# A change to a kernel

A Trainium2 kernel in raw Bass. Each change is traced through the code before it is run; then its result is given, and at the end why.

## The inputs

From the reference program:

~~~python
kernel_name = 'mk_dlrm_tower_d1_rec_r8_07d3df'
~~~

The reference program's inputs, by name, type and shape:

~~~text
dense_ctx: float32 [512, 16]
ids: int32 [512, 27]
tbl_0: float32 [1250, 128]
tbl_1: float32 [125000, 128]
tbl_2: float32 [1000, 128]
tbl_3: float32 [1000, 128]
tbl_4: float32 [12500, 128]
tbl_5: float32 [1250, 128]
tbl_6: float32 [1250, 128]
tbl_7: float32 [1250, 128]
tbl_8: float32 [12500, 128]
tbl_9: float32 [1250, 128]
tbl_10: float32 [1250, 128]
tbl_11: float32 [12500, 128]
tbl_12: float32 [1000, 128]
tbl_13: float32 [1250, 128]
tbl_14: float32 [12500, 128]
tbl_15: float32 [12500, 128]
tbl_16: float32 [1000, 128]
tbl_17: float32 [1000, 128]
tbl_18: float32 [12500, 128]
tbl_19: float32 [1000, 128]
tbl_20: float32 [12500, 128]
tbl_21: float32 [12500, 128]
tbl_22: float32 [1250, 128]
tbl_23: float32 [1250, 128]
tbl_24: float32 [1000, 128]
tbl_25: float32 [1000, 128]
tbl_26: float32 [1250, 128]
W_top1: float32 [367, 512]
b_top1: float32 [512]
W_top2: float32 [512, 256]
b_top2: float32 [256]
W_top3: float32 [256, 1]
~~~

## The kernel

This version passes the check below.

~~~python
import concourse.bass as bass
import concourse.mybir as mybir
from contextlib import ExitStack
F32 = mybir.dt.float32
F32R = mybir.dt.float32r
I32 = mybir.dt.int32
I16 = mybir.dt.int16
ALU = mybir.AluOpType
ACT = mybir.ActivationFunctionType
P = 128
BATCH, D, DENSE = 512, 128, 16
H1, H2 = 512, 256
ROWS = [1250, 125000, 1000, 1000, 12500, 1250, 1250, 1250, 12500, 1250, 1250, 12500, 1000, 1250,
        12500, 12500, 1000, 1000, 12500, 1000, 12500, 12500, 1250, 1250, 1000, 1000, 1250]
NF = len(ROWS)
BLOCKS = BATCH // P
TP = P
NS = 12
SMALL = ([f for f in range(NF) if ROWS[f] == 1000] + [f for f in range(NF) if ROWS[f] == 1250])[:NS]
BIG = [f for f in range(NF) if f not in SMALL]
ORDER = BIG + SMALL[-1:] + SMALL[:-1]
NB = len(BIG)
SLOT = [ORDER.index(f) for f in SMALL]
COLS = [slice(0, BATCH)] * (NS - 1) + [slice(2 * P, BATCH)]
WIDTH = [cols.stop - cols.start for cols in COLS]
CHUNKS = [-(-ROWS[f] // TP) for f in SMALL]
MAXCH = max(CHUNKS)
PIECES = [[(0, 2), (2, 4), (4, CHUNKS[t])] if t == 0 else [(0, CHUNKS[t])] for t in range(NS)]
PIECE0 = [sum(len(p) for p in PIECES[:t]) for t in range(NS)]
HI_OF = [[PIECE0[t] + 1 + [first <= ch < end for first, end in PIECES[t]].index(True) for ch in range(CHUNKS[t])]
         for t in range(NS)]
RUN = 4
RUNS = [[(r, min(r + RUN, b)) for a, b in PIECES[t] for r in range(a, b, RUN)] for t in range(NS)]
RUNS_DONE = [sum(len(runs) for runs in RUNS[:t + 1]) for t in range(NS)]
RUN_OF = [n for n, run in enumerate(run for t in range(NS) for run in RUNS[t]) for _ in range(*run)]
KINDS = sorted(set(CHUNKS))
DONE = [sum(CHUNKS[:t + 1]) for t in range(NS)]
BYACT = [1, 2] * (NS // 2)
ACT_HOTS = [sum(BYACT[:t]) for t in range(NS)]
DVE_HOTS = [sum(CHUNKS[:t]) - ACT_HOTS[t] for t in range(NS)]
LO = 2
LOS = [[(a, min(a + LO, CHUNKS[t])) for a in range(0, CHUNKS[t], LO)] for t in range(NS)]
LOS_DONE = [sum(len(los) for los in LOS[:t]) for t in range(NS)]
LOWAT = [[min(a + 1, CHUNKS[t] - BYACT[t] - 1) for a, _ in LOS[t]] for t in range(NS)]
RAWS, SPLITS, HOTS, EBANKS = 4, 3, 16, 3
GROUP = 4
GATHERED = [NB + 1] * 2 + [NB] * 2
GROUPS = [[list(range(q, min(q + GROUP, GATHERED[c]))) for q in range(0, GATHERED[c], GROUP)]
          for c in range(BLOCKS)]
NG = len(GROUPS[0])
BEFORE = {2: (0, 0), 4: (0, 1), 5: (0, 2), 7: (0, 3), 8: (1, 0), 9: (1, 1), 10: (1, 2)}
LAST = NS - 1
EMB_USES = ([use for t in range(LAST) for use in ([BEFORE[t]] if t in BEFORE else []) + [t]]
            + [(1, 3), (2, 0), LAST, (2, 1), "z0", (2, 2), "z1", (2, 3), (3, 0), "z2", (3, 1), (3, 2), (3, 3), "z3"])
DVE_COPIES = [(2, NG - 1), (3, NG - 1)]
USE = {what: n for n, what in enumerate(EMB_USES)}
BLOCK_USES = [USE[LAST - 1] + 1, USE[1, NG - 1] + 1] + [max(USE[c, NG - 1], USE[LAST]) + 1 for c in (2, 3)]
ND = NF - 1
FOLDS = ND // 2
NPAIR = FOLDS * NF
ZW = NPAIR + DENSE
KCH = [(k, min(P, ZW - k)) for k in range(0, ZW, P)]
LANES = 32
QUADS = P // LANES
GCOLS = LANES // 2 * ND
def pair_rows():
    rows = []
    for k in range(FOLDS):
        for p in range(NF):
            a, b = (p, k + 1) if p <= k else (NF - 1 - p, NF - 1 - k)
            i, j = sorted((ORDER[a], ORDER[b]))
            rows.append(j * (j - 1) // 2 + i)
    return rows + list(range(NPAIR, ZW))
def build(nc, ids, small_ids, small_tables, tables, dense, w1, b1, w2, b2, w3, out):
    ctx = ExitStack()
    with ctx:
        def sb(name, shape, dt=F32):
            return ctx.enter_context(nc.sbuf_tensor(name, shape, dt))
        def ps(name, shape):
            return ctx.enter_context(nc.psum_tensor(name, shape, F32))
        def sem(name):
            return ctx.enter_context(nc.semaphore(name))
        idx = sb("idx", [P, BLOCKS, NF], I32)
        sids = sb("sids", [TP, RAWS, BATCH], I16)
        raw = sb("raw", [TP, RAWS, MAXCH * D])
        hi = sb("hi", [TP, SPLITS, MAXCH * D], F32R)
        lo = sb("lo", [TP, SPLITS, MAXCH * D], F32R)
        hot = sb("hot", [TP, HOTS, BATCH], F32R)
        square = sb("square", [TP, 2, BATCH])
        negrow = sb("negrow", [TP, len(KINDS), MAXCH])
        rowid = sb("rowid", [TP, len(KINDS), MAXCH])
        ident = sb("ident", [P, P])
        upper = sb("upper", [P, FOLDS, NF])
        got = sb("got", [P, BLOCKS, NB + 1, D])
        et = sb("et", [P, BATCH, NF])
        dots = sb("dots", [P, ND, LANES])
        z = sb("z", [P, BLOCKS, ZW])
        zt = sb("zt", [P, len(KCH), P])
        h1t = sb("h1t", [P, H1 // P, P])
        h2t = sb("h2t", [P, H2 // P, P])
        y = sb("y", [1, P, BLOCKS])
        w1s = sb("w1s", [P, len(KCH), H1])
        w2s = sb("w2s", [P, H1 // P, H2])
        w3s = sb("w3s", [P, H2 // P])
        b1s = sb("b1s", [P, H1 // P])
        b2s = sb("b2s", [P, H2 // P])
        emb = [ps(f"emb{i}", [P, BATCH]) for i in range(EBANKS)]
        gram = ps("gram", [P, 2, 512])
        hid = [ps(f"hid{i}", [P, 2, 256]) for i in range(2)]
        tail = ps("tail", [P, 512])
        hid2 = [tail[:, 0:P], hid[0][:, 0, P:2 * P]]
        def group_views(c, g):
            slots = GROUPS[c][g]
            return (et[:, c * P:(c + 1) * P, slots[0]:slots[-1] + 1],
                    emb[USE[c, g] % EBANKS][:, 0:len(slots) * P].rearrange("p (q b) -> p b q", b=P))
        def uses_copied(engine, uses):
            by_dve = sum(what in DVE_COPIES for what in EMB_USES[:uses])
            zs = sum(isinstance(what, str) for what in EMB_USES[:uses])
            engine.wait_ge(emb_copied, uses - by_dve - zs)
            if by_dve:
                engine.wait_ge(emb_copied_dve, by_dve)
            if zs:
                engine.wait_ge(zt_copied, 2 * zs)
        def z_lines(c):
            return z[:, c, 0:NPAIR].rearrange("p (k i) -> p k i", i=NF)
        idx_in = sem("idx_in")
        table_in = [sem(f"table_in{n}") for n in range(sum(len(p) for p in PIECES))]
        sids_in = [sem(f"sids_in{t}") for t in range(NS)]
        dense_in = sem("dense_in")
        w1_in, w2_in, vec_in = sem("w1_in"), sem("w2_in"), sem("vec_in")
        filled, consts, rows_made = sem("filled"), sem("consts"), sem("rows_made")
        gram_cleared = sem("gram_cleared")
        hi_made, lo_made = sem("hi_made"), sem("lo_made")
        hot_made, act_hot_made, runs_used = sem("hot_made"), sem("act_hot_made"), sem("runs_used")
        squared, warmed = sem("squared"), sem("warmed")
        emb_full, emb_copied, emb_copied_dve = sem("emb_full"), sem("emb_copied"), sem("emb_copied_dve")
        gathered = [[sem(f"gathered{c}_{g}") for g in range(NG)] for c in range(BLOCKS)]
        gram_full, dots_made = sem("gram_full"), sem("dots_made")
        folded, z_made = sem("folded"), sem("z_made")
        zt_full, zt_copied = sem("zt_full"), sem("zt_copied")
        h1_full, h1_made = sem("h1_full"), sem("h1_made")
        h2_full, h2_made, h2_high_made = sem("h2_full"), sem("h2_made"), sem("h2_high_made")
        y_full, y_copied, y_out = sem("y_full"), sem("y_copied"), sem("y_out")
        block = ctx.enter_context(nc.Block())
        @block.sync
        def _(sp):
            sp.dma_start(idx[:, :, :], ids.rearrange("(p c) f -> p c f", c=BLOCKS)).then_inc(idx_in, 16)
            for t in range(NS):
                if t >= RAWS:
                    sp.wait_ge(runs_used, RUNS_DONE[t - RAWS])
                sp.dma_start(sids[:, t % RAWS, :], small_ids[t, :].partition_broadcast(TP)).then_inc(sids_in[t], 16)
                for n, (a, b) in enumerate(PIECES[t]):
                    sp.dma_start(raw[:, t % RAWS, a * D:b * D],
                                 small_tables[t][:, a * D:b * D]
                                 ).then_inc(table_in[PIECE0[t] + n], 16)
                if t == RAWS:
                    sp.dma_start(z[:, :, NPAIR:ZW], dense.rearrange("(p c) d -> p c d", c=BLOCKS)).then_inc(dense_in, 16)
                    sp.dma_start(w1s[:, :, :], w1.rearrange("(n p) m -> p n m", p=P)).then_inc(w1_in, 16)
                    sp.dma_start(w2s[:, :, :], w2.rearrange("(k p) m -> p k m", p=P)).then_inc(w2_in, 16)
                    sp.dma_start(w3s[:, :], w3).then_inc(vec_in, 16)
                    sp.dma_start(b1s[:, :], b1).then_inc(vec_in, 16)
                    sp.dma_start(b2s[:, :], b2).then_inc(vec_in, 16)
            sp.wait_ge(y_copied, BLOCKS)
            sp.dma_start(out.rearrange("b o -> o b"), y[:, :, :].rearrange("o p c -> o (p c)")).then_inc(y_out, 16)
            sp.wait_ge(y_out, 16)
        @block.gpsimd
        def _(pool):
            for n, ch in enumerate(KINDS):
                nc.gpsimd.iota(rowid[:, n, 0:ch], pattern=[[1, ch]], base=0, channel_multiplier=ch,
                               allow_small_or_imprecise_dtypes=True).then_inc(rows_made, 1)
                nc.gpsimd.iota(negrow[:, n, 0:ch], pattern=[[-1, ch]], base=0, channel_multiplier=-ch,
                               allow_small_or_imprecise_dtypes=True).then_inc(rows_made, 1)
            nc.gpsimd.memset(ident[:, :], 0.0).then_inc(filled, 1)
            nc.gpsimd.memset(upper[:, :, :], 0.0).then_inc(filled, 1)
            pool.wait_ge(filled, 2)
            nc.gpsimd.affine_select(out=ident[:, :], in_=ident[:, :], compare_op=ALU.not_equal, fill=1.0,
                                    base=0, pattern=[[-1, P]], channel_multiplier=1).then_inc(consts, 1)
            nc.gpsimd.affine_select(out=upper[:, :, :], in_=upper[:, :, :], compare_op=ALU.is_ge, fill=1.0,
                                    base=0, pattern=[[1, FOLDS], [-1, NF]], channel_multiplier=0).then_inc(consts, 1)
            pool.wait_ge(idx_in, 16)
            for c in range(BLOCKS):
                for g, slots in enumerate(GROUPS[c]):
                    for q in slots:
                        pool.indirect_dma_start(got[:, c, q, :], None, tables[ORDER[q]][:, :],
                                                bass.IndirectOffsetOnAxis(idx[:, c, ORDER[q]:ORDER[q] + 1], 0)
                                                ).then_inc(gathered[c][g], 16)
        @block.scalar
        def _(act):
            def split_high(t):
                if t >= SPLITS:
                    act.wait_ge(runs_used, RUNS_DONE[t - SPLITS])
                for n, (a, b) in enumerate(PIECES[t]):
                    act.wait_ge(table_in[PIECE0[t] + n], 16)
                    nc.scalar.activation(hi[:, t % SPLITS, a * D:b * D], raw[:, t % RAWS, a * D:b * D],
                                         ACT.Copy).then_inc(hi_made, 1)
            def copy_small(t):
                act.wait_ge(runs_used, RUNS_DONE[t])
                nc.scalar.activation(et[:, COLS[t], SLOT[t]], emb[USE[t] % EBANKS][:, 0:WIDTH[t]], ACT.Copy).then_inc(emb_copied, 1)
            def copy_group(c, g):
                act.wait_ge(emb_full, c * NG + g + 1)
                nc.scalar.activation(*group_views(c, g), ACT.Copy).then_inc(emb_copied, 1)
            def one_hots(t):
                act.wait_ge(sids_in[t], 16)
                for i in range(BYACT[t]):
                    ch, m = CHUNKS[t] - BYACT[t] + i, ACT_HOTS[t] + i
                    if m == 0:
                        act.wait_ge(warmed, 1)
                    if m >= 2:
                        act.wait_ge(act_hot_made, m - 1)
                    nc.scalar.activation(square[:, m % 2, 0:WIDTH[t]], sids[:, t % RAWS, COLS[t]], ACT.Square,
                                         bias=negrow[:, KINDS.index(CHUNKS[t]), ch:ch + 1]
                                         ).then_inc(squared, 1)
                for i in range(BYACT[t]):
                    n, m = DONE[t] - BYACT[t] + i, ACT_HOTS[t] + i
                    act.wait_ge(squared, m + 1)
                    if n >= HOTS:
                        act.wait_ge(runs_used, RUN_OF[n - HOTS] + 1)
                    nc.scalar.activation(hot[:, n % HOTS, 0:WIDTH[t]], square[:, m % 2, 0:WIDTH[t]], ACT.Relu,
                                         bias=1.0, scale=-1.0).then_inc(act_hot_made, 1)
            def fold_first(c):
                act.wait_ge(dots_made, 2 * c + 1)
                nc.scalar.activation(z_lines(c), dots[:, 0:FOLDS, 0:NF], ACT.Copy).then_inc(folded, 1)
            def relu_1(c, half):
                act.wait_ge(h1_full, 2 * c + half + 1)
                for i in range(2):
                    m = 2 * half + i
                    last = nc.scalar.activation(h1t[:, m, :], hid[half][:, i, 0:P], ACT.Relu,
                                                bias=b1s[:, m:m + 1])
                last.then_inc(h1_made, 1)
            def relu_2(c):
                act.wait_ge(h2_full, 2 * c + 1)
                nc.scalar.activation(h2t[:, 0, :], hid2[0], ACT.Relu, bias=b2s[:, 0:1]).then_inc(h2_made, 1)
            act.wait_ge(rows_made, 2 * len(KINDS))
            nc.scalar.activation(square[:, 0, 0:1], negrow[:, 0, 0:1], ACT.Square).then_inc(warmed, 1)
            split_high(0)
            one_hots(0)
            for t in range(LAST):
                split_high(t + 1)
                one_hots(t + 1)
                if t in BEFORE:
                    copy_group(*BEFORE[t])
                copy_small(t)
            act.wait_ge(vec_in, 48)
            copy_group(1, 3)
            copy_group(2, 0)
            fold_first(0)
            copy_small(LAST)
            copy_group(2, 1)
            relu_1(0, 0)
            relu_1(0, 1)
            fold_first(1)
            relu_2(0)
            copy_group(2, 2)
            relu_1(1, 0)
            relu_1(1, 1)
            relu_2(1)
            fold_first(2)
            copy_group(3, 0)
            copy_group(3, 1)
            relu_1(2, 0)
            copy_group(3, 2)
            relu_1(2, 1)
            relu_2(2)
            fold_first(3)
            relu_1(3, 0)
            relu_1(3, 1)
            relu_2(3)
        @block.vector
        def _(dve):
            nc.vector.memset(gram[:, :, :], 0.0).then_inc(gram_cleared, 1)
            dve.wait_ge(rows_made, 2 * len(KINDS))
            for t in range(NS):
                dve.wait_ge(sids_in[t], 16)
                for ch in range(CHUNKS[t] - BYACT[t]):
                    for n, (a, b) in enumerate(LOS[t]):
                        if ch == LOWAT[t][n]:
                            dve.wait_ge(hi_made, HI_OF[t][a])
                            nc.vector.tensor_tensor(
                                lo[:, t % SPLITS, a * D:b * D], raw[:, t % RAWS, a * D:b * D],
                                hi[:, t % SPLITS, a * D:b * D].bitcast(F32), ALU.subtract).then_inc(lo_made, 1)
                    n = DONE[t] - CHUNKS[t] + ch
                    if n >= HOTS:
                        dve.wait_ge(runs_used, RUN_OF[n - HOTS] + 1)
                    nc.vector.tensor_scalar(hot[:, n % HOTS, 0:WIDTH[t]], sids[:, t % RAWS, COLS[t]],
                                            rowid[:, KINDS.index(CHUNKS[t]), ch:ch + 1], None,
                                            ALU.is_equal).then_inc(hot_made, 1)
            def relu_2_high(c):
                dve.wait_ge(h2_full, 2 * c + 2)
                nc.vector.tensor_scalar(h2t[:, 1, :], hid2[1], b2s[:, 1:2], 0.0, ALU.add, ALU.max
                                        ).then_inc(h2_high_made, 1)
            def copy_last_group(c):
                dve.wait_ge(emb_full, (c + 1) * NG)
                nc.vector.tensor_copy(*group_views(c, NG - 1)).then_inc(emb_copied_dve, 1)
            def copy_y(c):
                dve.wait_ge(y_full, c + 1)
                nc.vector.tensor_copy(y[:, :, c], tail[0:1, H2:H2 + P]).then_inc(y_copied, 1)
            def make_z(c):
                dve.wait_ge(gram_full, c + 1)
                if c:
                    dve.wait_ge(z_made, c)
                    dve.wait_ge(folded, c)
                for a, b in ((0, FOLDS), (FOLDS, ND)):
                    nc.vector.transpose(
                        dots[:, a:b, :].rearrange("p j (h g) -> p j h g", h=2),
                        gram[:, :, 0:GCOLS].rearrange("p h (g j) -> p j h g", j=ND)[:, a:b]
                    ).then_inc(dots_made, 1)
                dve.wait_ge(dots_made, 2 * c + 2)
                dve.wait_ge(folded, c + 1)
                nc.vector.copy_predicated(z_lines(c), upper[:, :, :].bitcast(I32),
                                          dots[:, ND - 1:FOLDS - 1:-1, NF - 1::-1]).then_inc(z_made, 1)
            def copy_zt(c):
                dve.wait_ge(zt_full, c + 1)
                zbank = emb[USE[f"z{c}"] % EBANKS]
                full = len(KCH) - 1
                nc.vector.tensor_copy(zt[:, 0:full, :].rearrange("p n b -> p (n b)"),
                                      zbank[:, 0:full * P]).then_inc(zt_copied, 1)
                nc.vector.tensor_copy(zt[0:KCH[-1][1], full, :],
                                      zbank[0:KCH[-1][1], full * P:(full + 1) * P]).then_inc(zt_copied, 1)
            dve.wait_ge(consts, 2)
            dve.wait_ge(vec_in, 48)
            make_z(0)
            copy_zt(0)
            make_z(1)
            relu_2_high(0)
            copy_zt(1)
            copy_last_group(2)
            copy_y(0)
            relu_2_high(1)
            make_z(2)
            copy_y(1)
            copy_zt(2)
            copy_last_group(3)
            relu_2_high(2)
            make_z(3)
            copy_y(2)
            copy_zt(3)
            relu_2_high(3)
            copy_y(3)
        @block.tensor
        def _(pe):
            def look_up_run(t, run):
                a, b = RUNS[t][run]
                bank = emb[USE[t] % EBANKS][:, 0:WIDTH[t]]
                if run == 0 and USE[t] >= EBANKS:
                    uses_copied(pe, USE[t] - EBANKS + 1)
                pe.wait_ge(hi_made, HI_OF[t][a])
                for ch in range(a, b):
                    act_ch = ch - (CHUNKS[t] - BYACT[t])
                    if act_ch < 0:
                        pe.wait_ge(hot_made, DVE_HOTS[t] + ch + 1)
                    else:
                        pe.wait_ge(act_hot_made, ACT_HOTS[t] + act_ch + 1)
                    nc.tensor.matmul(bank, hi[:, t % SPLITS, ch * D:(ch + 1) * D],
                                     hot[:, (DONE[t] - CHUNKS[t] + ch) % HOTS, 0:WIDTH[t]],
                                     start=(ch == 0), stop=False)
                pe.wait_ge(lo_made, LOS_DONE[t] + -(-b // LO))
                for ch in range(a, b):
                    last = nc.tensor.matmul(bank, lo[:, t % SPLITS, ch * D:(ch + 1) * D],
                                            hot[:, (DONE[t] - CHUNKS[t] + ch) % HOTS, 0:WIDTH[t]],
                                            start=False, stop=(ch == CHUNKS[t] - 1))
                last.then_inc(runs_used, 1)
            def transpose_group(c, g):
                n = USE[c, g]
                pe.wait_ge(gathered[c][g], 16 * len(GROUPS[c][g]))
                if n >= EBANKS:
                    uses_copied(pe, n - EBANKS + 1)
                for i, q in enumerate(GROUPS[c][g]):
                    last = nc.tensor.transpose(emb[n % EBANKS][:, i * P:(i + 1) * P], got[:, c, q, :],
                                               ident[:, :])
                last.then_inc(emb_full, 1)
            def some_dots(c, quarter):
                if quarter == 0:
                    uses_copied(pe, BLOCK_USES[c])
                    if c:
                        pe.wait_ge(dots_made, 2 * c)
                for g in range(quarter * LANES // 4, (quarter + 1) * LANES // 4):
                    for s in range(QUADS):
                        b = c * P + s * LANES + g
                        last = nc.tensor.matmul(
                            gram[s * LANES:s * LANES + ND, g // 16, g % 16 * ND:(g % 16 + 1) * ND],
                            et[:, b, 0:ND], et[:, b, 1:NF], start=True, stop=True)
                if quarter == 3:
                    last.then_inc(gram_full, 1)
            def transpose_z(c):
                if c == 0:
                    pe.wait_ge(dense_in, 16)
                pe.wait_ge(z_made, c + 1)
                n = USE[f"z{c}"]
                zbank = emb[n % EBANKS]
                uses_copied(pe, n - EBANKS + 1)
                for n, (k, rows) in enumerate(KCH):
                    last = nc.tensor.transpose(zbank[0:rows, n * P:(n + 1) * P], z[:, c, k:k + rows],
                                               ident[:, :])
                last.then_inc(zt_full, 1)
            def layer_1(c, half):
                if c:
                    pe.wait_ge(h1_made, 2 * (c - 1) + half + 1)
                    if half == 0:
                        pe.wait_ge(h2_high_made, c)
                for i in range(2):
                    m = 2 * half + i
                    for n, (k, rows) in enumerate(KCH):
                        if m == 0 and n != 1:
                            pe.wait_ge(zt_copied, 2 * c + (n > 0) + 1)
                        last = nc.tensor.matmul(hid[half][:, i, 0:P], w1s[0:rows, n, m * P:(m + 1) * P],
                                                zt[0:rows, n, :], start=(n == 0), stop=(n == len(KCH) - 1))
                last.then_inc(h1_full, 1)
            def layer_2(c, half):
                if c and half == 0:
                    pe.wait_ge(y_copied, c)
                pe.wait_ge(h1_made, 2 * c + half + 1)
                for m in range(H2 // P):
                    for k in range(2 * half, 2 * half + 2):
                        last = nc.tensor.matmul(hid2[m], w2s[:, k, m * P:(m + 1) * P], h1t[:, k, :],
                                                start=(k == 0), stop=(k == H1 // P - 1))
                    if half == 1:
                        last.then_inc(h2_full, 1)
            def layer_3(c):
                for k in range(H2 // P):
                    pe.wait_ge((h2_made, h2_high_made)[k], c + 1)
                    last = nc.tensor.matmul(tail[0:1, H2:H2 + P], w3s[:, k:k + 1], h2t[:, k, :],
                                            start=(k == 0), stop=(k == H2 // P - 1))
                last.then_inc(y_full, 1)
            pe.wait_ge(consts, 2)
            for t in range(LAST):
                if t in BEFORE:
                    transpose_group(*BEFORE[t])
                for run in range(len(RUNS[t])):
                    look_up_run(t, run)
            pe.wait_ge(gram_cleared, 1)
            look_up_run(LAST, 0)
            some_dots(0, 0)
            look_up_run(LAST, 1)
            some_dots(0, 1)
            transpose_group(1, 3)
            some_dots(0, 2)
            transpose_group(2, 0)
            some_dots(0, 3)
            look_up_run(LAST, 2)
            transpose_group(2, 1)
            pe.wait_ge(w1_in, 16)
            pe.wait_ge(w2_in, 16)
            pe.wait_ge(vec_in, 48)
            some_dots(1, 0)
            transpose_z(0)
            some_dots(1, 1)
            layer_1(0, 0)
            some_dots(1, 2)
            layer_1(0, 1)
            some_dots(1, 3)
            layer_2(0, 0)
            layer_2(0, 1)
            transpose_group(2, 2)
            transpose_z(1)
            transpose_group(2, 3)
            layer_1(1, 0)
            layer_3(0)
            some_dots(2, 0)
            layer_1(1, 1)
            some_dots(2, 1)
            layer_2(1, 0)
            some_dots(2, 2)
            layer_2(1, 1)
            some_dots(2, 3)
            layer_3(1)
            transpose_group(3, 0)
            transpose_z(2)
            transpose_group(3, 1)
            layer_1(2, 0)
            transpose_group(3, 2)
            layer_1(2, 1)
            transpose_group(3, 3)
            layer_2(2, 0)
            some_dots(3, 0)
            some_dots(3, 1)
            layer_2(2, 1)
            some_dots(3, 2)
            some_dots(3, 3)
            layer_3(2)
            transpose_z(3)
            layer_1(3, 0)
            layer_1(3, 1)
            layer_2(3, 0)
            layer_2(3, 1)
            layer_3(3)
def kernel(**inputs):
    import numpy as np
    import concourse.bacc as bacc
    from concourse.bass_utils import run_bass_kernel_spmd
    def padded(a, rows):
        out = np.zeros((rows,) + a.shape[1:], a.dtype)
        out[:len(a)] = a
        return out
    given = {name: np.asarray(a) for name, a in inputs.items()}
    ids = given["ids"]
    arrays = {
        "ids": ids,
        "small_ids": ids.reshape(P, BLOCKS, NF).transpose(2, 1, 0).reshape(NF, BATCH)[SMALL].astype(np.int16),
        "dense": given["dense_ctx"],
        "w1": padded(given["W_top1"][pair_rows()], len(KCH) * P),
        "b1": given["b_top1"].reshape(H1 // P, P).T,
        "w2": given["W_top2"],
        "b2": given["b_top2"].reshape(H2 // P, P).T,
        "w3": given["W_top3"].reshape(H2 // P, P).T,
    }
    for f in ORDER[:GATHERED[0]]:
        arrays[f"tbl_{f}"] = given[f"tbl_{f}"]
    for t, f in enumerate(SMALL):
        arrays[f"small_{t}"] = padded(given[f"tbl_{f}"], CHUNKS[t] * TP).reshape(TP, CHUNKS[t] * D)
    arrays = {f"in_{k}": np.ascontiguousarray(a) for k, a in arrays.items()}
    nc = bacc.Bacc("TRN2", target_bir_lowering=False, num_devices=1)
    aps = {name[3:]: nc.dram_tensor(name, a.shape, mybir.dt.from_np(a.dtype), kind="ExternalInput").ap()
           for name, a in arrays.items()}
    out = nc.dram_tensor("out_y", (BATCH, 1), F32, kind="ExternalOutput").ap()
    tables = {f: aps.pop(f"tbl_{f}") for f in ORDER[:GATHERED[0]]}
    small_tables = [aps.pop(f"small_{t}") for t in range(NS)]
    build(nc, tables=tables, small_tables=small_tables, out=out, **aps)
    return run_bass_kernel_spmd(nc, [arrays], core_ids=[0]).results[0]["out_y"]
~~~

## The check

Each version is built for the chip and then run in the instruction-level simulator with its race detector on. The run must end, and the outputs must be finite and agree with the reference within bounds. A version can fail by a data race, a semaphore race, a deadlock, NaN or inf, wrong values, a read of memory that it has not written, or a refusal by the build. The simulator fills memory that was never written with NaN and refuses most reads of bytes that still belong to an earlier tile.

## Change 1, to the kernel above

~~~diff
--- before.py
+++ after.py
@@ -21,7 +21,7 @@
 ORDER = BIG + SMALL[-1:] + SMALL[:-1]
 NB = len(BIG)
 SLOT = [ORDER.index(f) for f in SMALL]
-COLS = [slice(0, BATCH)] * (NS - 1) + [slice(2 * P, BATCH)]
+COLS = [slice(0, BATCH)] * (NS - 1) + [slice(P, BATCH)]
 WIDTH = [cols.stop - cols.start for cols in COLS]
 CHUNKS = [-(-ROWS[f] // TP) for f in SMALL]
 MAXCH = max(CHUNKS)
@@ -44,17 +44,17 @@
 LOWAT = [[min(a + 1, CHUNKS[t] - BYACT[t] - 1) for a, _ in LOS[t]] for t in range(NS)]
 RAWS, SPLITS, HOTS, EBANKS = 4, 3, 16, 3
 GROUP = 4
-GATHERED = [NB + 1] * 2 + [NB] * 2
+GATHERED = [NB + 1] + [NB] * 3
 GROUPS = [[list(range(q, min(q + GROUP, GATHERED[c]))) for q in range(0, GATHERED[c], GROUP)]
           for c in range(BLOCKS)]
 NG = len(GROUPS[0])
 BEFORE = {2: (0, 0), 4: (0, 1), 5: (0, 2), 7: (0, 3), 8: (1, 0), 9: (1, 1), 10: (1, 2)}
 LAST = NS - 1
 EMB_USES = ([use for t in range(LAST) for use in ([BEFORE[t]] if t in BEFORE else []) + [t]]
-            + [(1, 3), (2, 0), LAST, (2, 1), "z0", (2, 2), "z1", (2, 3), (3, 0), "z2", (3, 1), (3, 2), (3, 3), "z3"])
+            + [(1, 3), (2, 0), (2, 1), "z0", (2, 2), "z1", (2, 3), (3, 0), (3, 1), "z2", (3, 2), (3, 3), "z3"])
 DVE_COPIES = [(2, NG - 1), (3, NG - 1)]
 USE = {what: n for n, what in enumerate(EMB_USES)}
-BLOCK_USES = [USE[LAST - 1] + 1, USE[1, NG - 1] + 1] + [max(USE[c, NG - 1], USE[LAST]) + 1 for c in (2, 3)]
+BLOCK_USES = [USE[LAST - 1] + 1] + [USE[c, NG - 1] + 1 for c in range(1, BLOCKS)]
 ND = NF - 1
 FOLDS = ND // 2
 NPAIR = FOLDS * NF
@@ -113,6 +113,11 @@
             slots = GROUPS[c][g]
             return (et[:, c * P:(c + 1) * P, slots[0]:slots[-1] + 1],
                     emb[USE[c, g] % EBANKS][:, 0:len(slots) * P].rearrange("p (q b) -> p b q", b=P))
+        def zt_views(c, n):
+            rows = KCH[n][1]
+            return zt[0:rows, n, :], emb[USE[f"z{c}"] % EBANKS][0:rows, n * P:(n + 1) * P]
+        def look_up_bank(t):
+            return hid[1][:, :, :].rearrange("p i m -> p (i m)")[:, 0:WIDTH[t]] if t == LAST else emb[USE[t] % EBANKS][:, :]
         def uses_copied(engine, uses):
             by_dve = sum(what in DVE_COPIES for what in EMB_USES[:uses])
             zs = sum(isinstance(what, str) for what in EMB_USES[:uses])
@@ -121,6 +126,7 @@
                 engine.wait_ge(emb_copied_dve, by_dve)
             if zs:
                 engine.wait_ge(zt_copied, 2 * zs)
+                engine.wait_ge(zt_mid_copied, zs)
         def z_lines(c):
             return z[:, c, 0:NPAIR].rearrange("p (k i) -> p k i", i=NF)
         idx_in = sem("idx_in")
@@ -134,10 +140,11 @@
         hot_made, act_hot_made, runs_used = sem("hot_made"), sem("act_hot_made"), sem("runs_used")
         squared, warmed = sem("squared"), sem("warmed")
         emb_full, emb_copied, emb_copied_dve = sem("emb_full"), sem("emb_copied"), sem("emb_copied_dve")
+        last_copied = sem("last_copied")
         gathered = [[sem(f"gathered{c}_{g}") for g in range(NG)] for c in range(BLOCKS)]
         gram_full, dots_made = sem("gram_full"), sem("dots_made")
         folded, z_made = sem("folded"), sem("z_made")
-        zt_full, zt_copied = sem("zt_full"), sem("zt_copied")
+        zt_full, zt_copied, zt_mid_copied = sem("zt_full"), sem("zt_copied"), sem("zt_mid_copied")
         h1_full, h1_made = sem("h1_full"), sem("h1_made")
         h2_full, h2_made, h2_high_made = sem("h2_full"), sem("h2_made"), sem("h2_high_made")
         y_full, y_copied, y_out = sem("y_full"), sem("y_copied"), sem("y_out")
@@ -195,7 +202,8 @@
                                          ACT.Copy).then_inc(hi_made, 1)
             def copy_small(t):
                 act.wait_ge(runs_used, RUNS_DONE[t])
-                nc.scalar.activation(et[:, COLS[t], SLOT[t]], emb[USE[t] % EBANKS][:, 0:WIDTH[t]], ACT.Copy).then_inc(emb_copied, 1)
+                nc.scalar.activation(et[:, COLS[t], SLOT[t]], look_up_bank(t), ACT.Copy
+                                     ).then_inc(last_copied if t == LAST else emb_copied, 1)
             def copy_group(c, g):
                 act.wait_ge(emb_full, c * NG + g + 1)
                 nc.scalar.activation(*group_views(c, g), ACT.Copy).then_inc(emb_copied, 1)
@@ -220,6 +228,10 @@
             def fold_first(c):
                 act.wait_ge(dots_made, 2 * c + 1)
                 nc.scalar.activation(z_lines(c), dots[:, 0:FOLDS, 0:NF], ACT.Copy).then_inc(folded, 1)
+            def copy_zt_ends(c):
+                for n in (0, 2):
+                    act.wait_ge(zt_full, len(KCH) * c + n + 1)
+                    nc.scalar.activation(*zt_views(c, n), ACT.Copy).then_inc(zt_copied, 1)
             def relu_1(c, half):
                 act.wait_ge(h1_full, 2 * c + half + 1)
                 for i in range(2):
@@ -243,25 +255,29 @@
             act.wait_ge(vec_in, 48)
             copy_group(1, 3)
             copy_group(2, 0)
+            copy_small(LAST)
             fold_first(0)
-            copy_small(LAST)
             copy_group(2, 1)
+            copy_zt_ends(0)
             relu_1(0, 0)
             relu_1(0, 1)
             fold_first(1)
             relu_2(0)
             copy_group(2, 2)
+            copy_zt_ends(1)
             relu_1(1, 0)
             relu_1(1, 1)
+            fold_first(2)
             relu_2(1)
-            fold_first(2)
             copy_group(3, 0)
+            copy_zt_ends(2)
             copy_group(3, 1)
             relu_1(2, 0)
             copy_group(3, 2)
             relu_1(2, 1)
+            fold_first(3)
             relu_2(2)
-            fold_first(3)
+            copy_zt_ends(3)
             relu_1(3, 0)
             relu_1(3, 1)
             relu_2(3)
@@ -308,40 +324,35 @@
                 dve.wait_ge(folded, c + 1)
                 nc.vector.copy_predicated(z_lines(c), upper[:, :, :].bitcast(I32),
                                           dots[:, ND - 1:FOLDS - 1:-1, NF - 1::-1]).then_inc(z_made, 1)
-            def copy_zt(c):
-                dve.wait_ge(zt_full, c + 1)
-                zbank = emb[USE[f"z{c}"] % EBANKS]
-                full = len(KCH) - 1
-                nc.vector.tensor_copy(zt[:, 0:full, :].rearrange("p n b -> p (n b)"),
-                                      zbank[:, 0:full * P]).then_inc(zt_copied, 1)
-                nc.vector.tensor_copy(zt[0:KCH[-1][1], full, :],
-                                      zbank[0:KCH[-1][1], full * P:(full + 1) * P]).then_inc(zt_copied, 1)
+            def copy_zt_middle(c):
+                dve.wait_ge(zt_full, len(KCH) * c + 2)
+                nc.vector.tensor_copy(*zt_views(c, 1)).then_inc(zt_mid_copied, 1)
             dve.wait_ge(consts, 2)
             dve.wait_ge(vec_in, 48)
             make_z(0)
-            copy_zt(0)
+            copy_zt_middle(0)
             make_z(1)
             relu_2_high(0)
-            copy_zt(1)
+            copy_zt_middle(1)
             copy_last_group(2)
             copy_y(0)
+            make_z(2)
             relu_2_high(1)
-            make_z(2)
+            copy_zt_middle(2)
             copy_y(1)
-            copy_zt(2)
             copy_last_group(3)
+            make_z(3)
             relu_2_high(2)
-            make_z(3)
+            copy_zt_middle(3)
             copy_y(2)
-            copy_zt(3)
             relu_2_high(3)
             copy_y(3)
         @block.tensor
         def _(pe):
             def look_up_run(t, run):
                 a, b = RUNS[t][run]
-                bank = emb[USE[t] % EBANKS][:, 0:WIDTH[t]]
-                if run == 0 and USE[t] >= EBANKS:
+                bank = look_up_bank(t)
+                if run == 0 and t < LAST and USE[t] >= EBANKS:
                     uses_copied(pe, USE[t] - EBANKS + 1)
                 pe.wait_ge(hi_made, HI_OF[t][a])
                 for ch in range(a, b):
@@ -371,6 +382,8 @@
             def some_dots(c, quarter):
                 if quarter == 0:
                     uses_copied(pe, BLOCK_USES[c])
+                    if c == 1:
+                        pe.wait_ge(last_copied, 1)
                     if c:
                         pe.wait_ge(dots_made, 2 * c)
                 for g in range(quarter * LANES // 4, (quarter + 1) * LANES // 4):
@@ -389,22 +402,24 @@
                 zbank = emb[n % EBANKS]
                 uses_copied(pe, n - EBANKS + 1)
                 for n, (k, rows) in enumerate(KCH):
-                    last = nc.tensor.transpose(zbank[0:rows, n * P:(n + 1) * P], z[:, c, k:k + rows],
-                                               ident[:, :])
-                last.then_inc(zt_full, 1)
-            def layer_1(c, half):
-                if c:
+                    nc.tensor.transpose(zbank[0:rows, n * P:(n + 1) * P], z[:, c, k:k + rows],
+                                        ident[:, :]).then_inc(zt_full, 1)
+            def layer_1_part(c, m):
+                half, i = divmod(m, 2)
+                if c and i == 0:
                     pe.wait_ge(h1_made, 2 * (c - 1) + half + 1)
                     if half == 0:
                         pe.wait_ge(h2_high_made, c)
-                for i in range(2):
-                    m = 2 * half + i
-                    for n, (k, rows) in enumerate(KCH):
-                        if m == 0 and n != 1:
-                            pe.wait_ge(zt_copied, 2 * c + (n > 0) + 1)
-                        last = nc.tensor.matmul(hid[half][:, i, 0:P], w1s[0:rows, n, m * P:(m + 1) * P],
-                                                zt[0:rows, n, :], start=(n == 0), stop=(n == len(KCH) - 1))
-                last.then_inc(h1_full, 1)
+                for n, (k, rows) in enumerate(KCH):
+                    if m == 0:
+                        pe.wait_ge(*((zt_copied, 2 * c + 1), (zt_mid_copied, c + 1), (zt_copied, 2 * c + 2))[n])
+                    last = nc.tensor.matmul(hid[half][:, i, 0:P], w1s[0:rows, n, m * P:(m + 1) * P],
+                                            zt[0:rows, n, :], start=(n == 0), stop=(n == len(KCH) - 1))
+                if i == 1:
+                    last.then_inc(h1_full, 1)
+            def layer_1(c, half):
+                layer_1_part(c, 2 * half)
+                layer_1_part(c, 2 * half + 1)
             def layer_2(c, half):
                 if c and half == 0:
                     pe.wait_ge(y_copied, c)
@@ -435,8 +450,8 @@
             transpose_group(1, 3)
             some_dots(0, 2)
             transpose_group(2, 0)
+            look_up_run(LAST, 2)
             some_dots(0, 3)
-            look_up_run(LAST, 2)
             transpose_group(2, 1)
             pe.wait_ge(w1_in, 16)
             pe.wait_ge(w2_in, 16)
@@ -452,32 +467,31 @@
             layer_2(0, 1)
             transpose_group(2, 2)
             transpose_z(1)
+            layer_3(0)
             transpose_group(2, 3)
             layer_1(1, 0)
-            layer_3(0)
             some_dots(2, 0)
-            layer_1(1, 1)
+            layer_1_part(1, 2)
             some_dots(2, 1)
+            layer_1_part(1, 3)
+            some_dots(2, 2)
             layer_2(1, 0)
-            some_dots(2, 2)
+            some_dots(2, 3)
             layer_2(1, 1)
-            some_dots(2, 3)
+            transpose_group(3, 0)
+            transpose_group(3, 1)
+            transpose_z(2)
             layer_3(1)
-            transpose_group(3, 0)
-            transpose_z(2)
-            transpose_group(3, 1)
+            transpose_group(3, 2)
             layer_1(2, 0)
-            transpose_group(3, 2)
+            transpose_group(3, 3)
             layer_1(2, 1)
-            transpose_group(3, 3)
+            for quarter in range(4):
+                some_dots(3, quarter)
             layer_2(2, 0)
-            some_dots(3, 0)
-            some_dots(3, 1)
             layer_2(2, 1)
-            some_dots(3, 2)
-            some_dots(3, 3)
+            transpose_z(3)
             layer_3(2)
-            transpose_z(3)
             layer_1(3, 0)
             layer_1(3, 1)
             layer_2(3, 0)
~~~

### Trace

1. The diff, in order.
- `COLS` last entry becomes `slice(P, BATCH)`, so `WIDTH[11]` goes from 256 to 384.
- `GATHERED` becomes [16, 15, 15, 15].
- `EMB_USES` loses `LAST`, and `z2` moves after `(3, 1)`. `BLOCK_USES` is rewritten.
- New helpers `zt_views` and `look_up_bank` appear; table `LAST` now accumulates in `hid[1]`.
- New semaphores: `last_copied`, `zt_mid_copied`.
- `copy_zt` on VectorE is replaced by `copy_zt_ends` (ScalarE, n = 0 and 2) and `copy_zt_middle` (VectorE, n = 1).
- `transpose_z` increments `zt_full` once per transpose, three per block.
- `layer_1` is split into parts. `some_dots(1, 0)` waits for `last_copied`.
- ScalarE, VectorE and TensorE orders are shuffled.

2. Constants. `SMALL` holds eight tables of 1000 rows and four of 1250, so `CHUNKS` is 8×8 then 4×10, and `NB` = 15. `SLOT[11]` = 15. Group (0,3) holds slots 12–15; (1,3), (2,3) and (3,3) hold 12–14. Is column 15 complete? Block 0 gets it from the gather, blocks 1–3 from the look-up of columns 128–511. `tables` holds `ORDER[:16]`, enough for q = 15.

3. Use numbers: t10 = 17, (1,3) = 18, (2,0) = 19, (2,1) = 20, z0 = 21, (2,2) = 22, z1 = 23, (2,3) = 24, (3,0) = 25, (3,1) = 26, z2 = 27, (3,2) = 28, (3,3) = 29, z3 = 30. `BLOCK_USES` = [18, 19, 25, 30]. `USE[LAST]` no longer exists. `look_up_run` guards it with `t < LAST`, and `look_up_bank` takes the `hid[1]` branch at t = 11. No KeyError follows. TensorE issues emb uses in exactly this order.

4. `hid[1]` as look-up bank. Its 384 fp32 columns are 1536 bytes inside one 2 KiB bank. Could `layer_1(0, 1)` overwrite it before ScalarE copies it? `some_dots(1, 0)` waits `last_copied` ≥ 1 and comes earlier on TensorE, so the write is held. No other group opens in `hid[1]` between the three runs. `copy_small(LAST)` waits for `RUNS_DONE[11]` and writes `et` columns 128–511, while block 0's dots read columns 0–127. The new bank is clean.

5. Copy counts. `some_dots(3, 0)` calls `uses_copied(30)`: two VectorE copies and three z uses give `emb_copied` ≥ 25. ScalarE makes 11 small copies and 14 group copies on that semaphore, 25 in all, and `LAST` goes to `last_copied`. `zt_copied` ≥ 6 and `zt_mid_copied` ≥ 3 are reached after block 2. For z2, `uses_copied(25)` needs `emb_copied` ≥ 22, `emb_copied_dve` ≥ 1, `zt_copied` ≥ 4 and `zt_mid_copied` ≥ 2, all produced before ScalarE blocks in `copy_zt_ends(2)`.

6. Deadlock, middle trip. ScalarE stops in `fold_first(2)` for `dots_made` ≥ 5. VectorE's `make_z(2)` needs `gram_full` ≥ 3, from `some_dots(2, 3)`. Before that TensorE runs `layer_2(1, 0)`, needing `y_copied` ≥ 1 and `h1_made` ≥ 3. `copy_y(0)` precedes `make_z(2)`, `layer_3(0)` precedes it on TensorE, and `relu_1(1, 0)` is already issued. Progress holds.
`copy_zt_ends(2)` sits before `copy_group(3, 1)` on ScalarE. `transpose_group(3, 1)` needs only uses 0–23 copied, so TensorE reaches `transpose_z(2)`. No cycle there.
Last block: `copy_last_group(3)` needs `emb_full` 16, issued before `some_dots(3, …)`. `make_z(3)` and `fold_first(3)` then proceed, and `transpose_z(3)` follows `layer_2(2, 1)`, whose `h1_made` ≥ 6 comes from `relu_1(2, 1)` ahead of `fold_first(3)`.

7. Reuse of `zt`, `h1t` and `h2t`. `transpose_z(1)`, (2) and (3) each follow every part of the previous block's `layer_1` on TensorE. The Trainium skill's TensorE page says matmuls complete in program order, so a `zt_full` value for block c+1 implies the earlier reads of `zt` are over. `layer_1(c+1, …)` follows `layer_2(c, 1)`, and `layer_2(c+1, 0)` waits for `y_copied`. At m = 0 the three waits are `zt_copied` 2c+1, `zt_mid_copied` c+1 and `zt_copied` 2c+2, matching ends and middle.

8. Replaced copies of the z bank. The old code raised `zt_full` only after `last`, so nothing else touched the bank once VectorE began. Now each transpose carries `.then_inc(zt_full, 1)` and all three write `zbank[0:rows, n * P:(n + 1) * P]`. `KCH` is (0,128), (128,128), (256,111), so columns 0–383 lie in one 2 KiB bank. For c = 0 the bank is `emb[21 % 3]` = `emb[0]`.
At `zt_full` = 1, ScalarE passes `act.wait_ge(zt_full, len(KCH) * c + n + 1)` with n = 0 and reads columns 0–127 of `emb[0]`. What holds TensorE's second and third transposes, into columns 128–255 and 256–383 of the same bank? The loop contains no wait. Bytes are disjoint, but bank and quadrants are the same.

9. Other engine pair in the same bank. At `zt_full` = 2, VectorE reads columns 128–255 while TensorE may write the third transpose. At `zt_full` = 3, ScalarE reads columns 256–383, and nothing orders that with VectorE's middle read. The Trainium skill's PSUM page says any two different engines in one bank and quadrant at once raise a collision, disjoint columns and read against read included, and that readers can get wrong data. `uses_copied` orders only later uses of the bank.

10. Could timing or another semaphore separate them? ScalarE before `copy_zt_ends(0)` waits for `emb_full` in `copy_group(2, 1)`, which TensorE raises before `transpose_z(0)`; it may be parked at the wait when the first transpose ends. TensorE then goes straight on to n = 1. No line closes the pair for c = 0, and c = 1, 2, 3 (banks 2, 0, 0) have the same shape.

11. Is the rest of the program bank-clean? `layer_1` waits `h2_high_made` before writing other columns of `hid[0]`, `layer_2` waits `y_copied` before writing other columns of `tail`, and `relu_1` starts after both parts of its bank. Those pairs stay ordered, so the z bank is the new unordered place.

12. Weighing. Counts, progress, column 15 and the `hid[1]` reuse hold. The one open place is the z bank shared by a TensorE write, a ScalarE read and a VectorE read with nothing between them, first met at `transpose_z(0)`. The forecast is a PSUM bank conflict reported as a data race. The doubt left is whether the check orders by bank or only by bytes, since the bytes are disjoint and correctly ordered.

Verdict before the run: it fails with a data race (chance of passing: 35 in 100).

### Result

The version failed with a data race.

~~~text
PsumBankConflict: PSUM bank conflict (core 0): Activation READ(emb0) and the earlier PE WRITE(emb0) both use PSUM bank 0, partitions 0-31, and nothing orders them: the earlier instruction is PE instruction #410 and engine Activation is only synchronized with PE instructions through #408.
Prior Instruction I-1495 :  PE Matmult out=[dt.float32@emb0_set+256:[[512, 111], [1, 128]]] in=[dt.float32@ident_set:[[128, 128], [1, 128]], dt.float32@z_set+256:[[1468, 128], [1, 111]]] start_tensor_calc=True stop_tensor_calc=True is_transpose=True tile_size=(128, 128) tile_position=(0, 0)  update:S[zt_full]++1
Current Instruction I-482 : ACT Activation wait:S[zt_full]>=1 out=[dt.float32@zt_set:[[384, 128], [1, 128]]] in=[dt.float32@emb0_set:[[512, 128], [1, 128]], 0, 1, 0] func=ActivationFunctionType.Copy  update:S[zt_copied]++1
~~~

## Trying a fix

Step 8 found it: I-482 reads `emb0` at `zt_full` >= 1 while I-1495, the transpose at column 256, may write bank 0. A repair must hold both readers until three transposes end and, for step 9's pair, order VectorE after ScalarE, in every block.

~~~diff
--- before.py
+++ after.py
@@ -231,5 +231,5 @@
             def copy_zt_ends(c):
                 for n in (0, 2):
-                    act.wait_ge(zt_full, len(KCH) * c + n + 1)
+                    act.wait_ge(zt_full, len(KCH) * (c + 1))
                     nc.scalar.activation(*zt_views(c, n), ACT.Copy).then_inc(zt_copied, 1)
             def relu_1(c, half):
@@ -326,5 +326,6 @@
                                           dots[:, ND - 1:FOLDS - 1:-1, NF - 1::-1]).then_inc(z_made, 1)
             def copy_zt_middle(c):
-                dve.wait_ge(zt_full, len(KCH) * c + 2)
+                dve.wait_ge(zt_full, len(KCH) * (c + 1))
+                dve.wait_ge(zt_copied, 2 * c + 2)
                 nc.vector.tensor_copy(*zt_views(c, 1)).then_inc(zt_mid_copied, 1)
             dve.wait_ge(consts, 2)
~~~

The count 3(c + 1) puts every TensorE write of the z bank before either reader, and `zt_copied` >= 2c + 2 puts both ScalarE reads before VectorE's. Later writes already wait for both copy semaphores. The new risk is a cycle through ScalarE, but everything before `copy_zt_ends(c)` there is satisfied without `copy_zt_middle(c)`. Semaphore totals do not change. What remains is a hidden fault in the shuffled orders or in `hid[1]`. Chance of passing: 90 in 100.

The patched version passed the check.

The run confirms that the patched order passes; the patched version was not run on a chip. It cures the fault, giving up the overlap of copies with transposes and of the two engines' copies with each other. The VectorE wait on `zt_full` is redundant beside `zt_copied`. The "must" before the patch is too strong in both halves. TensorE could instead wait for each copy before it starts the next transpose into the bank, and VectorE could also go first or between the ends. Neither hunk was tested alone.

## Why change 1 failed

The deciding rule, in the checker's report and in the Trainium skill's PSUM page, is that two engines may not use one bank and quadrant unordered, even at disjoint columns. The kernel before change 1 was protected by one increment after `last` and by copies on VectorE alone.

A chip would be harmed if the accesses overlap in time: the page measures a collision error for a TensorE write against a ScalarE read at disjoint columns, and colliding readers mostly get wrong data.

The trace in hindsight. Steps 8 to 10 decided it: step 8 found the ScalarE wait that passes too early, and step 10 found no line that orders the pair. Recounted: uses 21, 23, 27 and 30 give banks 0, 2, 0, 0; `emb_copied` reaches 25 from 11 small and 14 group copies; the z2 wait asks for 22. The result settles step 12's doubt, since the checker objects although the bytes are disjoint. Step 9's further pairs, VectorE against the third transpose and ScalarE against VectorE, were not reported by the first run. In the patched version the VectorE copy waits for all three transposes and for both ScalarE copies of its block, so those pairs are ordered too.

To carry over. When a change raises a semaphore per matmul or transpose, or splits the copies of one PSUM bank between engines, check that every remaining write and every other engine's read in that bank and quadrant is ordered, even where the columns are disjoint.
